# A change to a kernel

A Trainium2 kernel in raw Bass. Each change is traced through the code before it is run; then its result is given, and at the end why.

## The inputs

From the reference program:

~~~python
kernel_name = 'mk_recurrent_d1_jaxref_r8_22ec8c'
~~~

The reference program's inputs, by name, type and shape:

~~~text
L0_attn_x: float32 [4, 1024, 128]
L0_attn_Wqkv: float32 [384, 128]
L0_attn_Wout: float32 [128, 128]
L0_ffn_wqkv: float32 [2, 128, 1536]
L0_ffn_q_scale: float32 [2, 64]
L0_ffn_k_scale: float32 [2, 64]
L0_ffn_wo: float32 [2, 512, 128]
L0_ffn_ln_g: float32 [2, 128]
L0_ffn_ln_b: float32 [2, 128]
L0_ffn_w1: float32 [2, 128, 682]
L0_ffn_b1: float32 [2, 682]
L0_ffn_w2: float32 [2, 341, 128]
L0_ffn_b2: float32 [2, 128]
~~~

## The kernel

This version passes the check below. Parts that the changes do not touch are left out, as marked.

~~~python
from contextlib import ExitStack
import numpy as np
import concourse.bass as bass
from concourse import mybir
from concourse.alu_op_type import AluOpType as ALU
ACT = mybir.ActivationFunctionType
AX_X = mybir.AxisListType.X
F32 = mybir.dt.float32
F32R = mybir.dt.float32r
BF16 = mybir.dt.bfloat16
I32 = mybir.dt.int32
P = 128
BATCH, SEQ, DIM = 4, 1024, 128
TOKENS = BATCH * SEQ
TILES = TOKENS // P
TPB = SEQ // P
CHUNK = 512
CHUNKS = TOKENS // CHUNK
CPB = SEQ // CHUNK
TPC = CHUNK // P
ROW = SEQ + 1
DEPTH = 2
HEADS, HD, WIN = 8, 64, 64
INNER = HEADS * HD
HID = int(DIM * 4 * 2 / 3)
PARTS = [(c, min(P, HID - c)) for c in range(0, HID, P)]
NPART = len(PARTS)
AH, AHD, ABLK = 16, 8, 32
GROUPS, INGRP = 4, 4
BLKS = P // ABLK
VW = AHD + 1
NEG = -1e30
EPS = 1e-5
EXP_AND_LN = 6
def live(n, k, count):
    return not isinstance(n, int) or 0 <= n + k < count
def wait(eng, sem, value):
    if not isinstance(value, int) or value > 0:
        eng.wait_ge(sem, value)
def steps(first, last, step):
    for n in range(first, last + 1):
        step(n, n % 2)
def build(nc, a, out):
    with ExitStack() as ctx:
        def sb(name, shape, dt=F32):
            return ctx.enter_context(nc.sbuf_tensor(name, shape, dt))
        def sem(name):
            return ctx.enter_context(nc.semaphore(name))
        X = sb("X", [P, TOKENS])
        XS = [sb(f"XS{i}", [P, BATCH * ROW]) for i in range(2)]
        D = sb("D", [P, TOKENS])
        A_OUT = sb("A_OUT", [P, TOKENS])
# ... lines 53 to 55 left out
        mean_w = sb("mean_w", [P, P])
# ... lines 57 to 70 left out
        w1 = sb("w1", [P, 2, 2 * HID], F32R)
        w2 = sb("w2", [P, NPART, DIM])
        vecs = sb("vecs", [P, 3])
        b1 = sb("b1", [P, 2 * NPART])
        bias1 = sb("bias1", [P, 2 * NPART])
        scales = sb("scales", [P, 2, HD])
        split = sb("split", [P, 2, 2, CHUNK], F32R)
        sq = sb("sq", [P, 2, CHUNK])
        lnlog = sb("lnlog", [P, 2, CHUNK])
        tA = sb("tA", [P, CHUNK])
        tB = sb("tB", [P, CHUNK])
# ... lines 82 to 93 left out
        floor = sb("floor", [P, 3])
        centre_w = sb("centre_w", [P, P])
        amax = sb("amax", [P, 2, AH])
        nmax = sb("nmax", [P, 2, HEADS])
        rsum = sb("rsum", [P, 2, HEADS])
        rinv = sb("rinv", [P, 2, HEADS])
        prob = sb("prob", [P, 2, 2, CHUNK])
        pT = sb("pT", [P, 2, CHUNK])
# ... lines 102 to 108 stand in the diff
        qA, kR = XS[1], D
        qst, xst = kT[:, :, 0, 0:P], qT
# ... lines 111 to 116 stand in the diff
        ps = ctx.enter_context(nc.psum_tensor("ps", [P, 8, CHUNK], F32))
        const_in = sem("const_in")
        ltab_in = sem("ltab_in")
        lnx_in = [sem(f"lnx_in{i}") for i in range(CHUNKS // 2)]
        ident_in = sem("ident_in")
# ... lines 122 to 142 left out
        w1_made = sem("w1_made")
        bias_made = sem("bias_made")
        bias_mm = sem("bias_mm")
        ln_mean = sem("ln_mean")
        ln_centred = sem("ln_centred")
        ln_squared = sem("ln_squared")
# ... lines 149 to 154 stand in the diff
        ffn_lo = sem("ffn_lo")
        ffn_g = sem("ffn_g")
        ffn_a = sem("ffn_a")
        ffn_gelu = sem("ffn_gelu")
        ffn_hid = sem("ffn_hid")
        ffn_y = sem("ffn_y")
        x_new = sem("x_new")
# ... lines 162 to 186 left out
        l_v = sem("l_v")
# ... lines 188 to 209 left out
        l_exp = [sem("l_exp0"), sem("l_exp1")]
# ... lines 211 to 213 left out
        l_pTe = [sem("l_pTe0"), sem("l_pTe1")]
# ... lines 215 to 217 left out
        gate_x = sem("gate_x")
        gate_silu = sem("gate_silu")
        gate_mul = sem("gate_mul")
        gate_out = sem("gate_out")
        stored = sem("stored")
        block = ctx.enter_context(nc.Block())
        def x_before_local(L):
            return CHUNKS + L * (TILES + CHUNKS)
        def x_before_ffn(L):
# ... lines 227 to 232 stand in the diff
            return xs_before_local(L) + 32 * TILES
        def shifted(xs, j, width):
            per = SEQ // width
# ... lines 236 to 241 stand in the diff
        def _(sp):
            sp.dma_start(ident[:], a["ident"]).then_inc(ident_in, 16)
            for j in range(CHUNKS):
                sp.dma_start(part(D, j, CHUNK), part(a["xT"], j, CHUNK)).then_inc(lnx_in[j // 2], 16)
            loads = [(raw[:, 0:4 * P], a["awt"][:, 0:4 * P]), (mask_in, a["masks"]),
                     (hmask[:], a["hmask"]), (pmask[:], a["pmask"]), (arot[:], a["arot"]),
                     (awv[:], a["awt"][:, 4 * P:5 * P]), (awo[:], a["awo"])]
            for dst, src in loads:
                sp.dma_start(dst, src).then_inc(const_in, 16)
            sp.dma_start(ltab[:], a["ltab"]).then_inc(ltab_in, 16)
            def load_attn(L):
                sp.dma_start(raw[:], a["wqkv"][L]).then_inc(attn_in, 16)
                sp.dma_start(scales[:], a["scales"][L]).then_inc(attn_in, 16)
            def load_wo(L):
                sp.dma_start(wo[:], a["wo"][L].rearrange("(c p) n -> p c n", p=P)).then_inc(wo_in, 16)
            def load_ffn(L):
                sp.dma_start(raw1[:], a["w1"][L]).then_inc(ffn_in, 16)
                for c, (u, n) in enumerate(PARTS):
                    sp.dma_start(w2[0:n, c, :], a["w2"][L, u:u + n, :]).then_inc(ffn_in, 16)
                sp.dma_start(vecs[:], a["vecs"][L]).then_inc(ffn_in, 16)
                sp.dma_start(b1[:], a["b1"][L]).then_inc(ffn_in, 16)
# ... lines 263 to 280 left out
            for L in range(DEPTH):
# ... lines 282 to 296 left out
                def v_shifted(m):
                    if 0 <= m < TILES:
# ... lines 299 to 301 left out
                        sp.dma_start(VB[0:64, nxt, :], V[64:P, (base + m + 1) % 3, :]).then_inc(v_prev[nxt], 16)
# ... lines 303 to 310 left out
                if L == 0:
                    sp.wait_ge(zeros_made, 2)
                    sp.wait_ge(windows_zero, 1)
                    sp.dma_start(kT[:, 0, :, 0:WIN], kT[:, 1, :, P:P + WIN]).then_inc(k_prev[0], 16)
                    sp.dma_start(VB[0:64, 0, :], V[64:P, 0, :]).then_inc(v_prev[0], 16)
                steps(-0, TILES - 1 + 3, back)
                sp.wait_ge(x_new, x_before_ffn(L))
                sp.wait_ge(xs_dma, xs_before_ffn(L))
                if L + 1 < DEPTH:
                    load_wo(L + 1)
                    before = x_before_ffn(L) + 1
                    for done in range(before, before + CHUNKS):
                        copy_shifted(XS[0], done - before, CHUNK, done, xs_before_ffn(L) + 32 * (done - before))
# ... lines 324 to 336 stand in the diff
                return nc.tensor.matmul(o, l, r, start=start, stop=stop, skip_group_check=True)
            def mm3(o, l_hi, l_lo, r_hi, r_lo):
                mm(o, l_hi, r_hi, True, False)
                mm(o, l_hi, r_lo, False, False)
                return mm(o, l_lo, r_hi, False, True)
# ... lines 342 to 345 left out
            def centred(j):
                pe.wait_ge(lnx_in[j // 2], 32)
                wait(pe, x_new, j - 1)
                mm(ps[:, 4 + j % 2, :], centre_w[:], part(D, j, CHUNK)).then_inc(x_centred, 1)
            def variance(j):
                pe.wait_ge(x_squared, j + 1)
                wait(pe, x_log, j - 1)
                mm(ps[:, 6 + j % 2, :], mean_w[:], sq[:, j % 2, :]).then_inc(x_var, 1)
# ... lines 354 to 375 left out
            def a_tile(n, par):
                nxt = 1 - par
                if live(n, 1, TILES):
# ... lines 379 to 383 left out
                    for g in range(GROUPS):
                        for b in range(BLKS):
                            last = mm(ps[32 * b:32 * b + 32, g, 0:P],
# ... lines 387 to 393 left out
                if live(n, 0, TILES):
                    pe.wait_ge(a_exp, n + 1)
                    wait(pe, a_pTe, n)
                    for g in range(GROUPS):
                        last = turn(ps[:, 5, g * P:(g + 1) * P], pA[:, par, g * P:(g + 1) * P])
                    last.then_inc(a_pT, 1)
                if live(n, 1, TILES):
                    wait(pe, a_vexp, n + 1)
                    for b in range(BLKS):
                        last = mm(ps[:, 4, P * b:P * b + P], xst[:, nxt, b, :], awv[:])
# ... lines 404 to 418 left out
            def layer(L, tail):
# ... lines 420 to 473 left out
                def scores(m):
                    if 0 <= m < TILES:
# ... lines 476 to 491 left out
                        for s in range(4):
                            for w, grp in ((0, 0), (1, 1), (1, 0), (0, 1)):
                                last = mm(ps[half[w], 4 + grp, s * P:(s + 1) * P],
# ... lines 495 to 498 left out
                def probs_turned(m, grp):
                    if 0 <= m < TILES:
                        pe.wait_ge(l_prob[grp], base + m + 1)
                        wait(pe, l_pTe[1 - grp], base + m + grp)
                        for s in range(4):
                            last = turn(ps[:, 6, s * P:(s + 1) * P], prob[:, m % 2, grp, s * P:(s + 1) * P])
                        last.then_inc(l_pT[grp], 1)
                def output(m):
                    if 0 <= m < TILES:
# ... lines 508 to 516 left out
                        for c in range(4):
                            last = mm(ps[:, 3, 0:P], wo[:, c, :], oT[:, m % 2, c * P:(c + 1) * P], c == 0, c == 3)
                        last.then_inc(l_y, 1)
                def values_summed(m):
                    if 0 <= m < TILES:
# ... lines 522 to 528 left out
                        for s in range(4):
                            for w in range(2):
                                for grp in range(2):
                                    h = 2 * s + grp
                                    vv = (V[:, (base + m + 1) % 3] if w else VB[:, m % 2])[:, h * HD:(h + 1) * HD]
                                    last = mm(ps[64 * grp:64 * grp + 64, 7, s * P + 64 * w:s * P + 64 * w + 64],
                                              vv, pT[:, grp, s * P + 64 * w:s * P + 64 * w + 64])
                        last.then_inc(l_o, 1)
                def local(n, par):
                    q_projected(n + 3)
                    k_turned(n)
                    k_projected(n + 2)
                    probs_turned(n - 2, 1)
                    scores(n)
                    q_turned(n + 1)
                    v_projected(n + 1)
                    values_summed(n - 2)
                    output(n - 3)
                    probs_turned(n - 1, 0)
                def bias_products():
                    pe.wait_ge(l_exp[0], 4 * (base + TILES))
                    pe.wait_ge(ffn_in, 16 * N_FFN * (L + 1))
                    for c in range(2 * NPART):
                        u, n = PARTS[c % NPART]
                        u += (c // NPART) * HID
                        last = mm(ps[0:n, 4, c:c + 1], raw1[:, u:u + n], vecs[:, 1:2])
                    last.then_inc(bias_mm, 1)
                if L == 0:
                    pe.wait_ge(a_sub, TILES)
                    local(-3, 1)
                    a_tile(TILES - 1, 1)
                    a_tile(TILES, 0)
                    steps(-2, -2, local)
                else:
# ... lines 563 to 625 stand in the diff
        @block.scalar
        def _(act):
            def load_exp_and_ln():
                act.add_instruction(mybir.InstLoadActFuncSet(name=nc.get_next_instruction_name(),
                                                             engine=mybir.EngineType.Activation,
                                                             act_func_set_id=EXP_AND_LN))
            def squares(j):
                act.wait_ge(x_centred, j + 1)
                wait(act, x_var, j - 1)
                nc.scalar.activation(sq[:, j % 2, :], ps[:, 4 + j % 2, :], ACT.Square).then_inc(x_squared, 1)
            def log_variance(j):
                act.wait_ge(x_var, j + 1)
                nc.scalar.activation(logvar[:, j % 2, :], ps[:, 6 + j % 2, :], ACT.Ln, bias=floor[:, 2:3]).then_inc(x_log, 1)
            def inverse_std(j):
                act.wait_ge(x_log, j + 1)
                wait(act, x_new, j - 1)
                nc.scalar.activation(rstd_b[:, j % 2, :], logvar[:, j % 2, :], ACT.Exp, scale=-0.5).then_inc(x_rstd, 1)
            def high(j):
                act.wait_ge(x_new, j + 1)
                wait(act, a_qk_mm, 4 * (j - 1))
                nc.scalar.activation(split[:, j % 2, 0, :], part(X, j, CHUNK), ACT.Copy).then_inc(a_hi, 1)
# ... lines 647 to 688 left out
            for L in range(DEPTH):
# ... lines 690 to 710 left out
                def probs_copied(m, grp):
                    if 0 <= m < TILES:
                        act.wait_ge(l_pT[grp], base + m + 1)
                        wait(act, l_o, base + m)
                        nc.scalar.activation(pT[:, grp, :], ps[:, 6, :], ACT.Copy).then_inc(l_pTe[grp], 1)
                def o_copied(m):
                    if 0 <= m < TILES:
                        act.wait_ge(l_o, base + m + 1)
                        wait(act, l_y, base + m - 1)
                        nc.scalar.activation(oT[:, m % 2, :], ps[:, 7, :], ACT.Copy).then_inc(l_oe, 1)
# ... lines 721 to 725 left out
                def norm_log(m):
                    if 0 <= m < TILES:
                        act.wait_ge(l_floor, base + m + 1)
                        nc.scalar.activation(lognt[:, 1, :], lognt[:, 0, :], ACT.Ln,
                                             bias=floor[:, 1:2]).then_inc(l_log, 1)
# ... lines 731 to 736 left out
                def exponentials(m, grp):
                    if 0 <= m < TILES:
                        act.wait_ge(l_max[grp], base + m + 1)
                        for s in range(4):
                            col = slice(grp * 4 + s, grp * 4 + s + 1)
                            nc.scalar.activation(prob[:, m % 2, grp, s * P:(s + 1) * P],
                                                 ps[:, 4 + grp, s * P:(s + 1) * P], ACT.Exp, bias=nmax[:, m % 2, col],
                                                 accum_out=rsum[:, m % 2, col]).then_inc(l_exp[grp], 1)
                def local(n, par):
                    k_squared(n + 2)
                    probs_copied(n - 2, 1)
                    q_squared(n + 3)
                    norm_floor(n + 2)
                    q_copied(n + 1)
                    norm_log(n + 2)
                    norm_inverse(n + 2)
                    exponentials(n, 0)
                    exponentials(n, 1)
                    probs_copied(n - 1, 0)
                    k_copied(n + 1)
                    o_copied(n - 2)
                if L > 0:
# ... lines 759 to 814 stand in the diff
            def centre(base, j, src, bank):
                dve.wait_ge(ln_mean, base + j + 1)
                v.tensor_tensor(part(D, j, CHUNK), src, ps[:, bank, :], ALU.subtract).then_inc(ln_centred, 1)
            dve.wait_ge(ones_made, 1)
            v.memset(floor[:, 0:1], -1e-24)
            v.memset(floor[:, 1:2], 1e-24)
            v.memset(floor[:, 2:3], EPS)
            v.tensor_scalar(mean_w[:], ones[:], 1.0 / DIM, None, ALU.mult).then_inc(mean_made, 1)
            dve.wait_ge(ident_in, 16)
            dve.wait_ge(mean_made, 1)
            v.tensor_tensor(centre_w[:], ident[:], mean_w[:], ALU.subtract).then_inc(const_made, 1)
            v.tensor_copy(ident_bf[:], ident[:])
            def clear_first(xs):
                for b in range(BATCH):
                    last = v.memset(xs[64:P, b * ROW:b * ROW + 1], 0.0)
                last.then_inc(zeros_made, 1)
# ... lines 831 to 862 left out
            def a_tile(n, par):
# ... lines 864 to 879 left out
                if live(n, 0, TILES):
# ... lines 881 to 885 left out
                    v.tensor_tensor(oA[:, par, :].rearrange("p (h c) -> p h c", h=AH), o[:, :, 0:AHD],
                                    rinvA[:, par, :].unsqueeze(2).broadcast_to([P, AH, AHD]), ALU.mult).then_inc(a_on, 1)
            def attn_tables(L, i):
                dve.wait_ge(ltab_in, 16)
                dve.wait_ge(attn_in, 32 * (L + 1))
                sc = scales[:, i, :].unsqueeze(1).broadcast_to([P, TPB, HD])
                tab, rot = [t.rearrange("p i (n d) -> p i n d", d=HD) for t in (ltab, lrot)]
                v.tensor_tensor(rot[:, 2 * i], tab[:, 2 * i], sc, ALU.mult)
                for half in range(2):
                    d, o = slice(32 * half, 32 * half + 32), slice(32 - 32 * half, 64 - 32 * half)
                    v.tensor_tensor(rot[:, 2 * i + 1, :, d], tab[:, 2 * i + 1, :, d], sc[:, :, o], ALU.mult)
            def attn_hi(L):
                v.tensor_copy(wqkv[:, 0, :], raw[:]).then_inc(wqkv_hi, 1)
            def attn_lo(L):
                dve.wait_ge(wqkv_hi, 1 + L)
                v.tensor_tensor(wqkv[:, 1, :], raw[:], wqkv[:, 0, :].bitcast(F32), ALU.subtract).then_inc(wqkv_made, 1)
            steps(-1, 6, a_tile)
            attn_tables(0, 0)
            steps(7, 12, a_tile)
            attn_tables(0, 1)
            steps(13, 18, a_tile)
            attn_hi(0)
# ... lines 908 to 916 stand in the diff
            def ffn_bias(L):
                dve.wait_ge(bias_mm, 1 + L)
                n_last = PARTS[-1][1]
                full = lambda t: t.rearrange("p (s c) -> p s c", s=2)[:, :, 0:NPART - 1]
                rest = lambda t: t.rearrange("p (s c) -> p s c", s=2)[0:n_last, :, NPART - 1:NPART]
                v.tensor_tensor(full(bias1[:]), full(ps[:, 4, 0:2 * NPART]), full(b1[:]), ALU.add)
                v.tensor_tensor(rest(bias1[:]), rest(ps[:, 4, 0:2 * NPART]), rest(b1[:]), ALU.add).then_inc(bias_made, 1)
            def layer(L, tail):
                dve.wait_ge(wqkv_made, 1 + L)
                base = L * TILES
                def row8(tab, m, off, width):
                    return lrot[:, tab, bass.ds((m % TPB) * HD + off, width)].unsqueeze(1).broadcast_to([P, HEADS, width])
                def input_high(m):
                    if 0 <= m < TILES:
                        if L and m and m % TPC == 0:
                            dve.wait_ge(xs_dma, xs_before_ffn(L - 1) + 32 * (m // TPC + 1))
                        if L and m == TPC:
                            dve.wait_ge(ffn_a, NPART * L * CHUNKS)
                        wait(dve, l_v, base + m - 2 * TPC + 1)
                        v.tensor_copy(split[:, (m // TPC) % 2, 0, bass.ds((m % TPC) * P, P)],
                                      shifted(XS[0], m, P)).then_inc(split_hi, 1)
                def input_low(m):
                    if 0 <= m < TILES:
                        slot, cols = (m // TPC) % 2, bass.ds((m % TPC) * P, P)
# ... lines 941 to 943 left out
                def v_copied(m):
                    if 0 <= m < TILES:
                        dve.wait_ge(l_v, base + m + 1)
                        wait(dve, l_o, base + m - 2)
                        if base + m >= 2:
                            dve.wait_ge(v_prev[m % 2], 32 * ((base + m - 2) // 2 + 1))
                        v.tensor_copy(V[:, (base + m + 1) % 3, :], ps[:, 2, :]).then_inc(l_ve, 1)
# ... lines 951 to 984 left out
                def maxima(m, grp):
                    if 0 <= m < TILES:
                        dve.wait_ge(l_score[grp], base + m + 1)
                        v.tensor_reduce(nmax[:, m % 2, 4 * grp:4 * grp + 4],
                                        ps[:, 4 + grp, :].rearrange("p (s k) -> p s k", s=4),
                                        AX_X, ALU.max, negate=True).then_inc(l_max[grp], 1)
                def inverse_sums(m, grp):
                    if 0 <= m < TILES:
                        dve.wait_ge(l_exp[grp], 4 * (base + m + 1))
                        v.reciprocal(rinv[:, m % 2, 4 * grp:4 * grp + 4],
                                     rsum[:, m % 2, 4 * grp:4 * grp + 4]).then_inc(l_rinv[grp], 1)
                def added_to_x(m):
                    if 0 <= m < TILES:
                        dve.wait_ge(l_y, base + m + 1)
                        x = part(X, m, P)
                        v.tensor_tensor(x, x, ps[:, 3, 0:P], ALU.add).then_inc(x_new, 1)
                def local(n, par):
                    inverse_sums(n - 2, 1)
                    input_high(n + 5)
                    inverse_sums(n - 1, 0)
                    v_copied(n)
                    q_rotated(n + 2)
                    input_low(n + 5)
                    q_summed(n + 2)
                    k_summed(n + 2)
                    maxima(n, 0)
                    maxima(n, 1)
                    q_sin(n + 3)
                    q_cos(n + 3)
                    k_scaled(n + 2)
                    added_to_x(n - 3)
                if L == 0:
                    dve.wait_ge(xs_dma, xs_before_local(0))
                    steps(-5, -4, local)
                    a_tile(TILES - 1, 1)
                    steps(-3, -1, local)
                    dve.wait_ge(a_done, TILES)
                    clear_first(XS[1])
                else:
                    dve.wait_ge(xs_dma, xs_before_ffn(L - 1) + 32)
                    steps(-5, -4, local)
                    tail(CHUNKS, 0)
                    local(-3, 1)
                    local(-2, 0)
# ... lines 1029 to 1102 stand in the diff
        @block.gpsimd
        def _(pool):
            g = nc.gpsimd
            g.memset(ones[:], 1.0).then_inc(ones_made, 1)
            g.memset(V[:, 0, :], 0.0)
            g.memset(kT[:, 1, :, P:P + WIN], 0.0).then_inc(windows_zero, 1)
            pool.wait_ge(const_in, 16 * N_CONST)
            for s in range(2):
                last = g.tensor_copy(vexp[:, s, :].rearrange("p (b h c) -> p b h c", h=INGRP, c=VW)[:, :, :, AHD],
                                     pmask[:].unsqueeze(1).broadcast_to([P, BLKS * GROUPS, INGRP]))
            last.then_inc(vones_made, 1)
            def a_project(j, par):
                if live(j, 0, CHUNKS):
                    for i, (dst, s, t) in enumerate(((qA, tA, tB), (kR, kA, kB))):
                        pool.wait_ge(a_tab, 4 * j + 2 * i + 2)
                        g.tensor_tensor(part(dst, j, CHUNK), s[:], t[:], ALU.add).then_inc(a_rot, 1)
# ... lines 1119 to 1129 left out
            for L in range(DEPTH):
# ... lines 1131 to 1151 left out
                def k_sin(m):
                    if 0 <= m < TILES:
                        pool.wait_ge(l_kn, base + m + 1)
                        wait(pool, l_kr, base + m)
                        g.tensor_tensor(hd(kB[:])[:, :, 0:32], hd(kn[:])[:, :, 32:64], row8(3, m, 0, 32), ALU.mult)
                        g.tensor_tensor(hd(kB[:])[:, :, 32:64], hd(kn[:])[:, :, 0:32], row8(3, m, 32, 32),
                                        ALU.mult).then_inc(l_km, 1)
                def k_rotated(m):
                    if 0 <= m < TILES:
                        pool.wait_ge(l_km, base + m + 1)
                        wait(pool, l_trk, base + m - 1)
                        g.tensor_tensor(kr[:, m % 2, :], kA[:], kB[:], ALU.add).then_inc(l_kr, 1)
                def local(n, par):
                    k_cos(n + 2)
                    k_sin(n + 2)
                    normalised(n, 0)
# ... lines 1168 to 1174 stand in the diff
    c["ident"] = np.eye(P, dtype=f)
    i = np.arange(P) % WIN
    k = np.arange(2 * WIN)
    ok = np.where(k[None] < WIN, k[None] >= i[:, None], k[None] - WIN <= i[:, None])
    first = ok & (k[None] >= WIN)
    local = [np.tile(np.where(m, 0, NEG), (1, 4)) for m in (first, ok)]
    i, k = np.arange(P) % ABLK, np.arange(ABLK)
    c["masks"] = np.concatenate(local + [np.tile(np.where(k[None] <= i[:, None], 0, NEG), (1, INGRP))], 1).astype(f)
# ... lines 1183 to 1189 left out
    half = np.arange(0, HD, 2, dtype=f)
# ... lines 1191 to 1231 left out
~~~

## The check

Each version is built for the chip and then run in the instruction-level simulator with its race detector on. The run must end, and the outputs must be finite and agree with the reference within bounds. A version can fail by a data race, a semaphore race, a deadlock, NaN or inf, wrong values, a read of memory that it has not written, or a refusal by the build. The simulator fills memory that was never written with NaN and refuses most reads of bytes that still belong to an earlier tile. The race detector takes semaphore waits and drains, with what follows from them, as order. Queue order serves between TensorE's matmuls and transposes, except in the row-tile case below; on another engine it does not order a compute instruction's write after an earlier compute instruction's read, whatever the distance. It also counts as data races, when nothing orders them, two engines on one PSUM bank and 32-partition quadrant, reads included; two matmuls from different row tiles of one tiling mode into one bank and quadrant; and two Pool instructions in which different Q7 cores both read or both write the same 16 partitions, the cores being counted from each operand's start partition. A wait on an engine's compute instruction covers its earlier compute instructions. Most reads of SBUF or PSUM bytes last written under another tensor's name are refused, padding included.

## Change 1, to the kernel above

~~~diff
--- before.py
+++ after.py
@@ -102,7 +102,6 @@
         oT = sb("oT", [P, 2, CHUNK])
         mask_in = A_OUT[:, 0:2 * CHUNK + P]
         gel = (kA, kB, kn)
-        hid = prob[:].rearrange("p a b t -> p (a b) t")
         rstd = qr
         x_in = XS[0]
         logvar, rstd_b = oT, kr
@@ -111,6 +110,7 @@
         kexp = prob[:, 0]
         pA = prob[:, 1]
         vexp = sb("vexp", [P, 2, BLKS * GROUPS * INGRP * VW])
+        hidx = vexp[:, :, 0:CHUNK]
         rinvA = sb("rinvA", [P, 2, AH])
         oA = sb("oA", [P, 2, P])
         oAT = sb("oAT", [P, 2, P])
@@ -149,6 +149,8 @@
         ln_var = sem("ln_var")
         ln_rstd = sem("ln_rstd")
         ln_log = sem("ln_log")
+        gate_pool = sem("gate_pool")
+        gate_first = sem("gate_first")
         ln_scaled = sem("ln_scaled")
         xs_dma = sem("xs_dma")
         ffn_hi = sem("ffn_hi")
@@ -227,6 +229,7 @@
             return x_before_local(L) + TILES
         N_CONST = 7
         N_FFN = 3 + NPART
+        GATE_POOL = 5
         def xs_before_local(L):
             return 32 * (CHUNKS + L * (TILES + CHUNKS))
         def xs_before_ffn(L):
@@ -236,6 +239,8 @@
             return xs[:, bass.ds((j // per) * ROW + (j % per) * width, width)]
         def part(t, j, width):
             return t[:, bass.ds(j * width, width)]
+        def hid(j, c):
+            return prob[:, j % 2, c, :] if c < 2 else hidx[:, j % 2, :]
         def hd(ap):
             return ap.rearrange("p (h d) -> p h d", h=HEADS)
         @block.sync
@@ -324,13 +329,21 @@
                     load_ffn(L + 1)
             for half in range(2):
                 sp.dma_start(part(x_in, half, TOKENS // 2), part(a["xT"], half, TOKENS // 2)).then_inc(gate_x, 16)
-            for j in range(CHUNKS):
+            for j in range(CHUNKS - 1):
                 col, made = held(j * CHUNK), held(j + 1)
-                sp.wait_ge(gate_out, made)
+                if j < GATE_POOL:
+                    sp.wait_ge(gate_first, made)
+                else:
+                    sp.wait_ge(gate_out, j - GATE_POOL + 1)
                 sp.dma_start(out[:, bass.ds(col, CHUNK)], x_in[:, bass.ds(col, CHUNK)]).then_inc(stored, 16)
+            half = CHUNK // 2
+            for h in range(2):
+                sp.wait_ge(gate_out, CHUNKS - 1 - GATE_POOL + h + 1)
+                cols = bass.ds((CHUNKS - 1) * CHUNK + h * half, half)
+                sp.dma_start(out[:, cols], x_in[:, cols]).then_inc(stored, 16)
             sp.wait_ge(k_prev[0], 16 * (TILES * DEPTH // 2 + 1))
             sp.wait_ge(v_prev[0], 32 * TILES * DEPTH // 2 + 16)
-            sp.wait_ge(stored, 16 * CHUNKS)
+            sp.wait_ge(stored, 16 * (CHUNKS + 1))
         @block.tensor
         def _(pe):
             def mm(o, l, r, start=True, stop=True):
@@ -563,63 +576,75 @@
                     steps(-3, -2, local)
                     tail(CHUNKS, 0)
                 local(-1, 1)
-                steps(0, TILES - 2, local)
+                steps(0, TILES - 3, local)
                 fb, nb = L * CHUNKS, L * CHUNKS
-                def mean(j, bank):
+                def mean(j):
                     pe.wait_ge(xs_dma, xs_before_local(L) + 32 * TPC * (j + 1))
-                    mm(ps[:, bank, :], mean_w[:], shifted(XS[1], j, CHUNK)).then_inc(ln_mean, 1)
-                def variance(j, bank, slot):
+                    wait(pe, ln_log, nb + j)
+                    mm(ps[:, 0, :], mean_w[:], shifted(XS[1], j, CHUNK)).then_inc(ln_mean, 1)
+                def variance(j):
                     pe.wait_ge(ln_squared, nb + j + 1)
-                    mm(ps[:, bank, :], mean_w[:], sq[:, slot, :]).then_inc(ln_var, 1)
+                    mm(ps[:, 0, :], mean_w[:], sq[:, j % 2, :]).then_inc(ln_var, 1)
+                def up(j, c):
+                    u, n = PARTS[c]
+                    for side, off in ((0, HID), (1, 0)):
+                        if side == 0:
+                            wait(pe, ffn_gelu, NPART * (fb + j - 1) + c + 1)
+                        else:
+                            wait(pe, ffn_hid, NPART * (fb + j - 1) + c + 1)
+                        w = slice(off + u, off + u + n)
+                        mm3(ps[0:n, 1 + 2 * c + side, :], w1[:, 0, w], w1[:, 1, w], split[:, j % 2, 0, :],
+                            split[:, j % 2, 1, :]).then_inc(ffn_a if side else ffn_g, 1)
+                def down(j, cols=slice(0, CHUNK)):
+                    wait(pe, x_new, x_before_ffn(L) + j)
+                    for c, (u, n) in enumerate(PARTS):
+                        pe.wait_ge(ffn_hid, NPART * (fb + j) + c + 1)
+                        last = mm(ps[:, 7, cols], w2[0:n, c, :], hid(j, c)[0:n, cols], c == 0, c == NPART - 1)
+                    last.then_inc(ffn_y, 1)
+                def ffn(j):
+                    if j + 2 < CHUNKS:
+                        mean(j + 2)
+                    pe.wait_ge(ffn_lo, fb + j + 1)
+                    up(j, 0)
+                    if j + 2 < CHUNKS:
+                        variance(j + 2)
+                    down(j - 1)
+                    up(j, 1)
+                    up(j, 2)
                 pe.wait_ge(l_qm, base + TILES)
                 pe.wait_ge(l_sqq, base + TILES)
+                mean(0)
+                local(TILES - 2, 0)
+                variance(0)
+                local(TILES - 1, 1)
+                mean(1)
+                local(TILES, 0)
+                variance(1)
+                bias_products()
                 pe.wait_ge(l_kn, base + TILES)
-                mean(0, 0)
-                mean(1, 1)
-                local(TILES - 1, 1)
-                variance(0, 0, 0)
-                variance(1, 1, 1)
                 pe.wait_ge(l_ve, base + TILES)
-                mean(2, 2)
-                local(TILES, 0)
-                bias_products()
+                pe.wait_ge(w1_made, 1 + L)
+                pe.wait_ge(ffn_lo, fb + 1)
+                up(0, 0)
                 local(TILES + 1, 1)
+                mean(2)
                 local(TILES + 2, 0)
-                variance(2, 2, 0)
-                def ffn(j, par):
-                    def up(c):
-                        if live(j, 0, CHUNKS):
-                            u, n = PARTS[c]
-                            for side, off in ((0, HID), (1, 0)):
-                                if side == 0:
-                                    wait(pe, ffn_gelu, NPART * (fb + j - 1) + c + 1)
-                                else:
-                                    wait(pe, ffn_hid, NPART * (fb + j - 1) + c + 1)
-                                w = slice(off + u, off + u + n)
-                                mm3(ps[0:n, 1 + 2 * c + side, :], w1[:, 0, w], w1[:, 1, w], split[:, par, 0, :],
-                                    split[:, par, 1, :]).then_inc(ffn_a if side else ffn_g, 1)
-                    if live(j, 3, CHUNKS):
-                        pe.wait_ge(ln_log, nb + j + 3)
-                        mean(j + 3, 0)
-                    if live(j, 0, CHUNKS):
-                        pe.wait_ge(w1_made, 1 + L)
-                        pe.wait_ge(ffn_lo, fb + j + 1)
-                    up(0)
-                    up(1)
-                    if live(j, 3, CHUNKS):
-                        variance(j + 3, 0, 1 - par)
-                    up(2)
-                    if live(j, -1, CHUNKS):
-                        wait(pe, x_new, (x_before_ffn(L) + j - 1) if not isinstance(j, int) or j > 1 else 0)
-                        for c, (u, n) in enumerate(PARTS):
-                            pe.wait_ge(ffn_hid, NPART * (fb + j - 1) + c + 1)
-                            last = mm(ps[:, 7, :], w2[0:n, c, :], hid[0:n, c, :], c == 0, c == NPART - 1)
-                        last.then_inc(ffn_y, 1)
                 pe.wait_ge(x_new, x_before_ffn(L))
-                pe.wait_ge(ln_log, nb + 3)
                 pe.wait_ge(bias_made, 1 + L)
-                steps(0, CHUNKS - 1 if L + 1 < DEPTH else CHUNKS, ffn)
-                return ffn
+                up(0, 1)
+                variance(2)
+                pe.wait_ge(l_exp[1], 4 * (base + TILES))
+                pe.wait_ge(l_pTe[0], base + TILES)
+                pe.wait_ge(l_pTe[1], base + TILES)
+                up(0, 2)
+                for j in range(1, CHUNKS):
+                    ffn(j)
+                if L + 1 == DEPTH:
+                    for h in range(2):
+                        down(CHUNKS - 1, slice(h * CHUNK // 2, (h + 1) * CHUNK // 2))
+                def last_down(j, par):
+                    down(CHUNKS - 1)
+                return last_down
             tail = None
             for L in range(DEPTH):
                 tail = layer(L, tail)
@@ -759,56 +784,73 @@
                     load_exp_and_ln()
                 if L == 0:
                     a_tile(TILES, 0)
-                steps(-3, TILES - 2, local)
+                steps(-3, TILES - 3, local)
                 fb, nb = L * CHUNKS, L * CHUNKS
-                def squares(j, slot):
+                def squares(j):
                     act.wait_ge(ln_centred, nb + j + 1)
                     wait(act, ln_var, nb + j - 1)
-                    nc.scalar.activation(sq[:, slot, :], part(D, j, CHUNK), ACT.Square).then_inc(ln_squared, 1)
-                def inverse_deviation(j, bank):
+                    nc.scalar.activation(sq[:, j % 2, :], part(D, j, CHUNK), ACT.Square).then_inc(ln_squared, 1)
+                def inverse_deviation(j):
                     act.wait_ge(ln_var, nb + j + 1)
                     wait(act, ln_rstd, nb + j - 1)
-                    nc.scalar.activation(lnlog[:, j % 2, :], ps[:, bank, :], ACT.Ln, bias=floor[:, 2:3]).then_inc(ln_log, 1)
+                    nc.scalar.activation(lnlog[:, j % 2, :], ps[:, 0, :], ACT.Ln, bias=floor[:, 2:3]).then_inc(ln_log, 1)
                     act.wait_ge(ln_log, nb + j + 1)
                     wait(act, ln_scaled, nb + j - 1)
                     nc.scalar.activation(rstd[:, j % 2, :], lnlog[:, j % 2, :], ACT.Exp, scale=-0.5).then_inc(ln_rstd, 1)
-                def ffn(j, par):
-                    if live(j, 3, CHUNKS):
-                        squares(j + 3, 1 - par)
-                    if live(j, 0, CHUNKS):
-                        for c, (u, n) in enumerate(PARTS):
-                            if c == 2 and live(j, 3, CHUNKS):
-                                load_exp_and_ln()
-                                inverse_deviation(j + 3, 0)
-                            act.wait_ge(ffn_g, NPART * (fb + j) + c + 1)
-                            wait(act, ffn_hid, NPART * (fb + j - 1) + c + 1)
-                            nc.scalar.activation(gel[c][0:n, :], ps[0:n, 1 + 2 * c, :], ACT.Gelu,
-                                                 bias=bias1[0:n, NPART + c:NPART + c + 1]).then_inc(ffn_gelu, 1)
-                    if live(j, 2, CHUNKS):
-                        act.wait_ge(ln_scaled, fb + j + 3)
-                        wait(act, ffn_a, NPART * (fb + j + 1))
-                        nc.scalar.activation(split[:, par, 0, :], tA[:], ACT.Copy).then_inc(ffn_hi, 1)
-                    if L + 1 == DEPTH and live(j, -3, CHUNKS):
-                        act.wait_ge(x_new, x_before_ffn(L) + j - 2)
-                        x = part(X, j - 3, CHUNK)
-                        nc.scalar.activation(x, x, ACT.Silu).then_inc(gate_silu, 1)
-                squares(0, 0)
-                squares(1, 1)
-                local(TILES - 1, 1)
-                local(TILES, 0)
-                squares(2, 0)
-                local(TILES + 1, 1)
+                def gelu(j, c):
+                    u, n = PARTS[c]
+                    act.wait_ge(ffn_g, NPART * (fb + j) + c + 1)
+                    wait(act, ffn_hid, NPART * (fb + j - 1) + c + 1)
+                    nc.scalar.activation(gel[c][0:n, :], ps[0:n, 1 + 2 * c, :], ACT.Gelu,
+                                         bias=bias1[0:n, NPART + c:NPART + c + 1]).then_inc(ffn_gelu, 1)
+                def ffn(j):
+                    if j + 2 < CHUNKS:
+                        squares(j + 2)
+                    gelu(j, 0)
+                    if j + 2 < CHUNKS:
+                        load_exp_and_ln()
+                        inverse_deviation(j + 2)
+                    gelu(j, 1)
+                    gelu(j, 2)
+                def silu(j, cols):
+                    x = X[:, bass.ds(j * CHUNK + cols.start, cols.stop - cols.start)]
+                    nc.scalar.activation(x, x, ACT.Silu).then_inc(gate_silu, 1)
+                squares(0)
+                local(TILES - 2, 0)
+                probs_copied(TILES - 3, 1)
                 act.wait_ge(l_trq, base + TILES)
-                for j in range(3):
-                    inverse_deviation(j, j)
-                for j, t in enumerate((tA, tB)):
-                    act.wait_ge(ln_scaled, fb + j + 1)
-                    nc.scalar.activation(split[:, j, 0, :], t[:], ACT.Copy).then_inc(ffn_hi, 1)
+                inverse_deviation(0)
+                exponentials(TILES - 1, 0)
+                exponentials(TILES - 1, 1)
+                probs_copied(TILES - 2, 0)
+                o_copied(TILES - 3)
+                probs_copied(TILES - 2, 1)
+                squares(1)
+                probs_copied(TILES - 1, 0)
+                o_copied(TILES - 2)
+                inverse_deviation(1)
                 act.wait_ge(bias_made, 1 + L)
-                if L + 1 < DEPTH:
-                    steps(0, CHUNKS - 1, ffn)
-                else:
-                    steps(0, CHUNKS + 2, ffn)
+                gelu(0, 0)
+                probs_copied(TILES - 1, 1)
+                o_copied(TILES - 1)
+                squares(2)
+                load_exp_and_ln()
+                inverse_deviation(2)
+                gelu(0, 1)
+                gelu(0, 2)
+                for j in range(1, CHUNKS):
+                    ffn(j)
+                    if L + 1 == DEPTH and j == CHUNKS - 2:
+                        for k in range(GATE_POOL):
+                            act.wait_ge(x_new, x_before_ffn(L) + k + 1)
+                            silu(k, slice(0, CHUNK))
+                if L + 1 == DEPTH:
+                    for k in range(GATE_POOL, CHUNKS - 1):
+                        act.wait_ge(x_new, x_before_ffn(L) + k + 1)
+                        silu(k, slice(0, CHUNK))
+                    for h in range(2):
+                        act.wait_ge(x_new, x_before_ffn(L) + CHUNKS + h)
+                        silu(CHUNKS - 1, slice(h * CHUNK // 2, (h + 1) * CHUNK // 2))
         @block.vector
         def _(dve):
             v = nc.vector
@@ -908,9 +950,10 @@
             steps(19, 22, a_tile)
             attn_lo(0)
             steps(23, TILES - 2, a_tile)
-            def ffn_weights(L):
+            def ffn_weights_hi(L):
                 dve.wait_ge(ffn_in, 16 * N_FFN * (L + 1))
                 v.tensor_scalar(w1[:, 0, :], raw1[:], vecs[:, 0:1], None, ALU.mult).then_inc(w1_hi, 1)
+            def ffn_weights_lo(L):
                 dve.wait_ge(w1_hi, 1 + L)
                 v.scalar_tensor_tensor(w1[:, 1, :], raw1[:], vecs[:, 0:1], w1[:, 0, :].bitcast(F32), ALU.mult,
                                        ALU.subtract).then_inc(w1_made, 1)
@@ -1029,74 +1072,89 @@
                     tail(CHUNKS + 1, 1)
                     local(-1, 1)
                     dve.wait_ge(xs_dma, xs_before_local(L))
-                steps(0, TILES - 2, local)
+                steps(0, 19, local)
+                ffn_weights_hi(L)
+                local(20, 0)
+                ffn_weights_lo(L)
+                steps(21, TILES - 3, local)
                 fb, nb = L * CHUNKS, L * CHUNKS
                 gate = L + 1 == DEPTH
-                def lows(j, slot, t):
-                    dve.wait_ge(ln_scaled, fb + j + 1)
-                    dve.wait_ge(ffn_hi, fb + j + 1)
-                    v.tensor_tensor(split[:, slot, 1, :], t[:], split[:, slot, 0, :].bitcast(F32),
-                                    ALU.subtract).then_inc(ffn_lo, 1)
-                def ffn(j, par):
-                    def hidden(c):
-                        if live(j, -1, CHUNKS):
-                            u, n = PARTS[c]
-                            dve.wait_ge(ffn_gelu, NPART * (fb + j - 1) + c + 1)
-                            dve.wait_ge(ffn_a, NPART * (fb + j - 1) + c + 1)
-                            v.scalar_tensor_tensor(hid[0:n, c, :], ps[0:n, 2 + 2 * c, :], bias1[0:n, c:c + 1],
-                                                   gel[c][0:n, :], ALU.add, ALU.mult).then_inc(ffn_hid, 1)
-                    wait(dve, ffn_y, (fb + j - 1) if live(j, -1, CHUNKS) else 0)
-                    hidden(0)
-                    if live(j, 3, CHUNKS):
-                        centre(nb, j + 3, shifted(XS[1], j + 3, CHUNK), 0)
-                    hidden(1)
-                    hidden(2)
-                    if live(j, -2, CHUNKS):
-                        dve.wait_ge(ffn_y, fb + j - 1)
-                        x = part(X, j - 2, CHUNK)
-                        v.scalar_tensor_tensor(x, ps[:, 7, :], vecs[:, 2:3], x, ALU.add, ALU.add).then_inc(x_new, 1)
-                    if live(j, 2, CHUNKS):
-                        dve.wait_ge(ln_rstd, nb + j + 3)
-                        wait(dve, ffn_hi, fb + j + 2)
-                        wait(dve, ffn_lo, fb + j + 2)
-                        v.tensor_tensor(tA[:], part(D, j + 2, CHUNK), rstd[:, par, :], ALU.mult).then_inc(ln_scaled, 1)
-                        lows(j + 2, par, tA)
-                    if gate and live(j, -4, CHUNKS):
-                        dve.wait_ge(gate_silu, j - 3)
-                        s, x = part(A_OUT, j - 4, CHUNK), part(x_in, j - 4, CHUNK)
-                        v.tensor_tensor(s, s, part(X, j - 4, CHUNK), ALU.mult).then_inc(gate_mul, 1)
-                        dve.wait_ge(gate_mul, j - 3)
-                        dve.wait_ge(gate_x, 32)
-                        v.tensor_tensor(x, x, s, ALU.add).then_inc(gate_out, 1)
-                centre(nb, 0, shifted(XS[1], 0, CHUNK), 0)
-                centre(nb, 1, shifted(XS[1], 1, CHUNK), 1)
-                local(TILES - 1, 1)
-                local(TILES, 0)
-                ffn_weights(L)
-                centre(nb, 2, shifted(XS[1], 2, CHUNK), 2)
+                def norm_centre(j):
+                    centre(nb, j, shifted(XS[1], j, CHUNK), 0)
+                def scaled(j):
+                    dve.wait_ge(ln_rstd, nb + j + 1)
+                    wait(dve, ffn_lo, fb + j - 1)
+                    v.tensor_tensor((tA, tB)[j % 2][:], part(D, j, CHUNK), rstd[:, j % 2, :], ALU.mult).then_inc(ln_scaled, 1)
+                def hidden(j, c):
+                    u, n = PARTS[c]
+                    wait(dve, ffn_y, (fb + j - 1) if j > 1 else 0)
+                    dve.wait_ge(ffn_gelu, NPART * (fb + j) + c + 1)
+                    dve.wait_ge(ffn_a, NPART * (fb + j) + c + 1)
+                    v.scalar_tensor_tensor(hid(j, c)[0:n, :], ps[0:n, 2 + 2 * c, :], bias1[0:n, c:c + 1],
+                                           gel[c][0:n, :], ALU.add, ALU.mult).then_inc(ffn_hid, 1)
+                def summed(j, cols=slice(0, CHUNK), made=0):
+                    dve.wait_ge(ffn_y, fb + j + made + 1)
+                    x = X[:, bass.ds(j * CHUNK + cols.start, cols.stop - cols.start)]
+                    v.scalar_tensor_tensor(x, ps[:, 7, cols], vecs[:, 2:3], x, ALU.add, ALU.add).then_inc(x_new, 1)
+                def gated(j, cols, count):
+                    span = bass.ds(j * CHUNK + cols.start, cols.stop - cols.start)
+                    dve.wait_ge(gate_silu, count + 1)
+                    v.tensor_tensor(A_OUT[:, span], A_OUT[:, span], X[:, span], ALU.mult).then_inc(gate_mul, 1)
+                    dve.wait_ge(gate_mul, count - GATE_POOL + 1)
+                    dve.wait_ge(gate_x, 32)
+                    v.tensor_tensor(x_in[:, span], x_in[:, span], A_OUT[:, span], ALU.add).then_inc(gate_out, 1)
+                def ffn(j):
+                    if j + 2 < CHUNKS:
+                        norm_centre(j + 2)
+                    hidden(j, 0)
+                    summed(j - 1)
+                    if j + 2 < CHUNKS:
+                        scaled(j + 2)
+                    hidden(j, 1)
+                    hidden(j, 2)
+                norm_centre(0)
+                local(TILES - 2, 0)
+                inverse_sums(TILES - 3, 1)
+                inverse_sums(TILES - 2, 0)
+                inverse_sums(TILES - 2, 1)
+                v_copied(TILES - 1)
+                maxima(TILES - 1, 0)
+                maxima(TILES - 1, 1)
+                scaled(0)
+                added_to_x(TILES - 4)
+                inverse_sums(TILES - 1, 0)
+                norm_centre(1)
+                inverse_sums(TILES - 1, 1)
+                added_to_x(TILES - 3)
                 ffn_bias(L)
-                local(TILES + 1, 1)
-                def scaled(j, t):
-                    dve.wait_ge(ln_rstd, nb + j + 1)
-                    v.tensor_tensor(t[:], part(D, j, CHUNK), rstd[:, j, :], ALU.mult).then_inc(ln_scaled, 1)
-                local(TILES + 2, 0)
-                scaled(0, tA)
-                scaled(1, tB)
-                lows(0, 0, tA)
-                lows(1, 1, tB)
-                dve.wait_ge(bias_made, 1 + L)
-                if L + 1 < DEPTH:
-                    steps(0, CHUNKS - 3, ffn)
-                    attn_tables(L + 1, 0)
-                    attn_tables(L + 1, 1)
-                    ffn(CHUNKS - 2, 0)
-                    attn_hi(L + 1)
-                    attn_lo(L + 1)
-                    ffn(CHUNKS - 1, 1)
-                else:
-                    for j in range(CHUNKS + 4):
-                        ffn(j, j % 2)
-                return ffn
+                scaled(1)
+                hidden(0, 0)
+                added_to_x(TILES - 2)
+                norm_centre(2)
+                added_to_x(TILES - 1)
+                scaled(2)
+                hidden(0, 1)
+                hidden(0, 2)
+                for j in range(1, CHUNKS):
+                    if not gate and j == CHUNKS - 3:
+                        attn_tables(L + 1, 0)
+                        attn_tables(L + 1, 1)
+                    if not gate and j == CHUNKS - 2:
+                        attn_hi(L + 1)
+                        attn_lo(L + 1)
+                    ffn(j)
+                if gate:
+                    for k in range(GATE_POOL, CHUNKS - 2):
+                        gated(k, slice(0, CHUNK), k)
+                    gated(CHUNKS - 2, slice(0, CHUNK), CHUNKS - 2)
+                    for h in range(2):
+                        cols = slice(h * CHUNK // 2, (h + 1) * CHUNK // 2)
+                        summed(CHUNKS - 1, cols, h)
+                        gated(CHUNKS - 1, cols, CHUNKS - 1 + h)
+                def tail(j, par):
+                    if j == CHUNKS + 1:
+                        summed(CHUNKS - 1)
+                return tail
             tail = None
             for L in range(DEPTH):
                 tail = layer(L, tail)
@@ -1168,7 +1226,28 @@
                     k_rotated(n + 2)
                     normalised(n, 1)
                     q_scaled(n + 3)
-                steps(-3, TILES - 1 + 0, local)
+                steps(-3, TILES - 1, local)
+                fb = L * CHUNKS
+                def norm_high(j):
+                    pool.wait_ge(ln_scaled, fb + j + 1)
+                    wait(pool, ffn_a, (NPART * (fb + j - 1)) if j > 1 else 0)
+                    g.tensor_copy(split[:, j % 2, 0, :], (tA, tB)[j % 2][:]).then_inc(ffn_hi, 1)
+                def norm_low(j):
+                    pool.wait_ge(ffn_hi, fb + j + 1)
+                    g.tensor_tensor(split[:, j % 2, 1, :], (tA, tB)[j % 2][:], split[:, j % 2, 0, :].bitcast(F32),
+                                    ALU.subtract).then_inc(ffn_lo, 1)
+                pool.wait_ge(l_v, base + TILES)
+                for j in range(CHUNKS):
+                    norm_high(j)
+                    norm_low(j)
+                if L + 1 == DEPTH:
+                    pool.wait_ge(gate_x, 32)
+                    for j in range(GATE_POOL):
+                        s, x = part(A_OUT, j, CHUNK), part(x_in, j, CHUNK)
+                        pool.wait_ge(gate_silu, j + 1)
+                        g.tensor_tensor(s, s, part(X, j, CHUNK), ALU.mult).then_inc(gate_pool, 1)
+                        pool.wait_ge(gate_pool, j + 1)
+                        g.tensor_tensor(x, x, s, ALU.add).then_inc(gate_first, 1)
 def shape_constants():
     f = np.float32
     c = {}
~~~

### Trace

1. Hunks.
- `hid` becomes `hid(j, c)`: `prob[:, j % 2, c]` for c < 2, else `hidx = vexp[:, :, 0:CHUNK]`.
- New semaphores `gate_pool`, `gate_first`; `GATE_POOL = 5`.
- SP: seven full stores and two half stores, `stored` 16·9.
- PE: mean and variance always in bank 0; `up(0, 0)` interleaved with the last `local` steps; last `down` split in column halves of bank 7.
- ACT: tail written out by hand; the `split` high copy leaves; Silu regrouped.
- DVE: `ffn_weights` split and moved to steps 19–20; `lows` leaves; `scaled` alternates `tA`/`tB`; `summed` and `gated` take columns.
- Pool: `norm_high`, `norm_low`, gating of chunks 0–4.

2. Shapes and legality. HID = 341, PARTS = (0,128), (128,128), (256,85). `vexp` has 4·4·4·9 = 576 columns, so 0:512 fits. `hidden(j, 2)` writes rows 0:85 under the name `vexp` before `down` reads the same rows. The Pool instructions use only SBUF operands over all 128 partitions from 0. Pool writes `split`, an F32R tensor. The Trainium skill does not say whether a GpSimd copy may have that output type, so this stays an open risk for the build.

3. ACT tail against the removed `local` steps. TILES = 32. After `local(30)`, ACT issues `probs_copied(29, 1)` by hand. `local(31)` would have issued `probs_copied(29, 1)`, `exponentials(31, ·)`, `probs_copied(30, 0)` and `o_copied(29)`; all are present once. `local(30)` itself covers (28,1), (29,0), `o_copied(28)` and `k_copied(31)`. The rest, (30,1), (31,0), (31,1), `o_copied(30)`, `o_copied(31)`, are present. Counts are complete.

4. DVE tail. `local(30)` does `inverse_sums(28,1)`, (29,0), `maxima(30)`, `added_to_x(27)`. By hand follow (29,1), (30,0), (30,1), (31,0), (31,1), `v_copied(31)`, `maxima(31)`, `added_to_x(28..31)`. Nothing is lost or doubled. `inverse_sums(30,1)` needs ACT's `exponentials(30,1)`, inside ACT's `local(30)`, which does not need later DVE work.

5. Can bank 0 deadlock or race? `mean(0)` at L = 0 waits `xs_dma` ≥ 32·8 + 32·4, long met. DVE `norm_centre(0)`, ACT `squares(0)`, then PE `variance(0)` waits `ln_squared` ≥ 1, which follows the DVE read through `ln_centred`. `mean(1)` waits `ln_log` ≥ 1, given by `inverse_deviation(0)`; before it ACT's `probs_copied(29,1)` needs PE's `probs_turned(29,1)` in `local(31)`, which stands before `mean(1)`. `variance(1)` needs `squares(1)`, behind `probs_copied(30,1)`, fed by PE `local(32)`, and `norm_centre(1)`, behind `scaled(0)` and `added_to_x(28)`, fed by `output(28)` in PE `local(31)`. No cycle. Which banks the q and k projections use is in lines left out.

6. `up(0, 0)` between `local(32)` and `local(33)`. It writes banks 1 and 2 after `l_kn` and `l_ve` ≥ 32. It waits `ffn_lo` ≥ 1: Pool finishes its `local` steps (needing `l_rinv` for 31), `l_v` ≥ 32 and `ln_scaled` ≥ 1, all issued earlier. ACT's `gelu(0,0)` waits `bias_made`; DVE's `ffn_bias` follows `added_to_x(29)`, fed by PE `local(32)`, and `bias_mm`, before `up(0,0)`. PE's `probs_turned(31,1)` waits `l_pTe[0]` ≥ 32, issued on ACT before the gelu. `gelu` writes `kA`; Pool's `k_rotated(31)` read precedes `ffn_lo`, hence `ffn_g`. Closed.

7. Does `hidden(0, 0)` overwrite `prob[:, 0, 0]` too early? That slot serves m = 30, grp 0, read by `probs_turned(30,0)` in PE `local(31)`. The wait on `ffn_a` ≥ 1 is on a later PE instruction and covers it. `hidden(0,1)` and the slot-1 writes follow `up` matmuls issued after `local(34)`. For j > 1, `ffn_y` ≥ fb + j − 1 is `down(j − 2)`, the last reader of the slot. `up(0,1)` into banks 3 and 4 waits `x_new` and `bias_made`; `up(0,2)` into banks 5 and 6 waits `l_exp[1]` and `l_pTe`. These close.

8. `split` and `tA`/`tB`. `norm_high(2)` waits `ffn_a` ≥ 3, the end of `up(0,2)`, which needs only `ln_squared` ≥ 3 and `l_pTe`. `scaled(2)` waits `ffn_lo` ≥ 1 before rewriting `tA`. `ffn(1)` on PE: `mean(3)` waits `ln_log` ≥ 3; `down(0)` waits `ffn_hid` ≥ 3, after `scaled(2)` on DVE, which needs `inverse_deviation(2)`, fed by `variance(2)`. In order. Whether `tA` is free of attention readers at `scaled(0)` rests on lines left out.

9. Bank 7 in the steady loop. `down(j)` waits `x_new` ≥ `x_before_ffn(L) + j`, which is `summed(j − 1)`. At L = 0 that is 40 + j. `down(0)` also follows `o_copied(31)` through `x_new` ≥ 40. Each write is ordered after the last read.

10. Bank 7 on the last chunk, L = 1. `x_before_ffn(1)` = 8 + 40 + 32 = 80, fb = 8. PE runs `down(7, 0:256)` then `down(7, 256:512)`. Both begin with `wait(pe, x_new, x_before_ffn(L) + j)` = 87, met by `summed(6)`, and `ffn_hid` ≥ 46, 47, 48. The first half raises `ffn_y` to 16. DVE's `summed(7, 0:256, 0)` waits `ffn_y` ≥ 8 + 7 + 0 + 1 = 16 and reads `ps[:, 7, 0:256]` on all 128 partitions, raising `x_new` to 88. Is the second half's write ordered against that read? PE never waits for 88, and its waits are already met. Before the read, DVE runs `gated(5)` and `gated(6)`, waiting `gate_silu` ≥ 7, `gate_mul` and `gate_x`. ACT's `silu(6)` waits `x_new` ≥ 87 and follows `gelu(7,2)`, that is `ffn_g` from `up(7,2)`, earlier than either `down`. No chain leads from `ffn_y` = 17 to the first `summed`. So the three matmuls into `ps[:, 7, 256:512]` and the DVE read of `ps[:, 7, 0:256]` are unordered. The Trainium skill, "PSUM — Partial Sum Buffer", states that two engines on one bank and quadrant collide even at disjoint columns, and the check counts it as a data race. The `start` flag of the second half clears only bits, so values alone would survive. The race is certain in the ordering.

11. Gate counts. `gate_silu`: 1–5 for Pool, 6, 7 for k = 5, 6, then 8, 9 for the halves after `x_new` ≥ 88, 89. `gated` with count 5 waits `gate_silu` ≥ 6 and `gate_mul` ≥ 1; counts 7, 8 wait 8, 9 and 3, 4. SP waits `gate_first` 1–5, `gate_out` 1, 2, then 3, 4. Each semaphore has one incrementing engine. Consistent.

12. Moved `ffn_weights_hi` at step 20. For L = 1 `load_ffn(1)` stands after the copies of layer 0, and `w1` readers of layer 0 finished before `summed(7)`. The first load stands in lines left out. The ACT table after `gelu(0,0)` is reloaded before `inverse_deviation(2)`.

13. Weighing. No deadlock or count fault appears on the printed lines. A refusal of the Pool write to F32R is possible but rests on no printed rule. The bank 7 conflict of step 10 holds on every schedule, late in the run, and any earlier unseen hazard in the tightened tail would most likely be of the same kind. The forecast is a data race on PSUM bank 7.

Verdict before the run: it fails with a data race (chance of passing: 6 in 100).

### Result

The version failed with a data race.

~~~text
PsumBankConflict: PSUM bank conflict (core 0): DVE READ(ps) and the earlier PE WRITE(ps) both use PSUM bank 7, partitions 0-31, and nothing orders them: the earlier instruction is PE instruction #6127 and engine DVE is only synchronized with PE instructions through #6124.
Prior Instruction I-9556 :  PE Matmult wait:S[ffn_hid]>=48 out=[dt.float32@ps_set+3840:[[4096, 128], [1, 256]]] in=[dt.float32@vexp_set+832:[[1152, 85], [1, 256]], dt.float32@w2_set+256:[[384, 85], [1, 128]]] start_tensor_calc=False stop_tensor_calc=True tile_size=(128, 128) tile_position=(0, 0)  update:S[ffn_y]++1
Current Instruction I-16058 : DVE TensorScalarPtr wait:S[ffn_y]>=16 out=[dt.float32@X_set+3584:[[4096, 128], [1, 256]]] in=[dt.float32@ps_set+3584:[[4096, 128], [1, 256]], dt.float32@vecs_set+2:[[3, 128], [1, 1]], dt.float32@X_set+3584:[[4096, 128], [1, 256]]] op0=AluOpType.add reverse0=False op1=AluOpType.add reverse1=False apply_transpose=False is_tensor_scalar_addr=False is_scalar_tensor_tensor=True is_tensor_tensor_scan=False negate_second_output=False  update:S[x_new]++1
~~~

## Trying a fix

Step 10 found it: I-9556 (PE #6127, offset 3840) writes bank 7's second half; I-16058 waits `ffn_y` >= 16 and reads offset 3584, synchronized only through #6124. A repair must separate the banks or order the read first. Free bank 0 keeps the halves overlapping.

~~~diff
--- before.py
+++ after.py
@@ -596,9 +596,9 @@
                         mm3(ps[0:n, 1 + 2 * c + side, :], w1[:, 0, w], w1[:, 1, w], split[:, j % 2, 0, :],
                             split[:, j % 2, 1, :]).then_inc(ffn_a if side else ffn_g, 1)
-                def down(j, cols=slice(0, CHUNK)):
+                def down(j, cols=slice(0, CHUNK), bank=7):
                     wait(pe, x_new, x_before_ffn(L) + j)
                     for c, (u, n) in enumerate(PARTS):
                         pe.wait_ge(ffn_hid, NPART * (fb + j) + c + 1)
-                        last = mm(ps[:, 7, cols], w2[0:n, c, :], hid(j, c)[0:n, cols], c == 0, c == NPART - 1)
+                        last = mm(ps[:, bank, cols], w2[0:n, c, :], hid(j, c)[0:n, cols], c == 0, c == NPART - 1)
                     last.then_inc(ffn_y, 1)
                 def ffn(j):
@@ -641,6 +641,7 @@
                     ffn(j)
                 if L + 1 == DEPTH:
+                    pe.wait_ge(ln_log, nb + CHUNKS)
                     for h in range(2):
-                        down(CHUNKS - 1, slice(h * CHUNK // 2, (h + 1) * CHUNK // 2))
+                        down(CHUNKS - 1, slice(h * CHUNK // 2, (h + 1) * CHUNK // 2), (7, 0)[h])
                 def last_down(j, par):
                     down(CHUNKS - 1)
@@ -1093,8 +1094,8 @@
                     v.scalar_tensor_tensor(hid(j, c)[0:n, :], ps[0:n, 2 + 2 * c, :], bias1[0:n, c:c + 1],
                                            gel[c][0:n, :], ALU.add, ALU.mult).then_inc(ffn_hid, 1)
-                def summed(j, cols=slice(0, CHUNK), made=0):
+                def summed(j, cols=slice(0, CHUNK), made=0, bank=7):
                     dve.wait_ge(ffn_y, fb + j + made + 1)
                     x = X[:, bass.ds(j * CHUNK + cols.start, cols.stop - cols.start)]
-                    v.scalar_tensor_tensor(x, ps[:, 7, cols], vecs[:, 2:3], x, ALU.add, ALU.add).then_inc(x_new, 1)
+                    v.scalar_tensor_tensor(x, ps[:, bank, cols], vecs[:, 2:3], x, ALU.add, ALU.add).then_inc(x_new, 1)
                 def gated(j, cols, count):
                     span = bass.ds(j * CHUNK + cols.start, cols.stop - cols.start)
@@ -1150,5 +1151,5 @@
                     for h in range(2):
                         cols = slice(h * CHUNK // 2, (h + 1) * CHUNK // 2)
-                        summed(CHUNKS - 1, cols, h)
+                        summed(CHUNKS - 1, cols, h, (7, 0)[h])
                         gated(CHUNKS - 1, cols, CHUNKS - 1 + h)
                 def tail(j, par):
~~~

The first half stays in bank 7, the second goes to bank 0, whose last reader is the `Ln` of chunk 7. PE waits `ln_log` >= 16, which ACT reaches in `ffn(5)`, so no cycle arises. Matmul and read name the same bank, and no count changes. The run had come almost to its end, so only the last sums, gates and stores could hide another fault; their counts agree. Wrong values remain a small risk. Chance of passing: 88 in 100.

The patched version passed the check.

The run confirms that no race is left under the check; the patched version was not run on a chip. The patch cures the fault, and the second half's matmuls may still run beside the first half's sum. The try's "must separate the banks or order the read first" is too narrow: a first `summed` that waits for `ffn_y` ≥ 17 would put the read after both halves' writes, and would give that overlap up. The bank change is the cure. `pe.wait_ge(ln_log, nb + CHUNKS)` adds no order: `ffn_hid` ≥ 48 comes after `scaled(7)` on DVE, which waits `ln_rstd` ≥ 16, raised after the last `Ln`. No run tested that hunk alone, and no other printed `down` is split.

## Why change 1 failed

The deciding rule is in the check and in the Trainium skill, "PSUM — Partial Sum Buffer": two engines on one bank and quadrant collide even at disjoint columns. The original kernel wrote bank 7 whole and raised `ffn_y` once per chunk, after the last matmul. Change 1 raises it after each half of the last chunk, and nothing orders the second half's matmuls against the first half's read. On a chip an overlap in time raises `PSUM_COLLISION` and can corrupt the read; whether the two overlap there was not tested.

The trace in hindsight. The forecast was right, and step 10 decided it. Step 8 is false in "needs only `ln_squared` ≥ 3 and `l_pTe`": `up(0, 2)` also stands behind `l_exp[1]` ≥ 4·32 = 128 at L = 0, `x_new` ≥ 40 and `bias_made`. The build accepted the Pool write to F32R `split`, which settles the doubt of step 2 for the build only. Steps 5, 8, 9 and 12 rested partly on left-out lines. The patched version keeps those accesses, so the checker found no fault there. No second fault was named.

To carry over. When a matmul output is split into column halves so that a reader can start early, check that the half being read and the half being written lie in different PSUM banks or quadrants, or that waits, directly or through a chain, order one of the two accesses after the other. Disjoint columns of one bank and quadrant do not separate two engines.
